# A change to a kernel

A Trainium2 kernel in raw Bass. Each change is traced through the code before it is run; then its result is given, and at the end why.

## The inputs

From the reference program:

~~~python
kernel_name = 'mk_decoder_preln_d1_seqx_r4_030a76'
~~~

The reference program's inputs, by name, type and shape:

~~~text
x: float32 [8, 256, 256]
ctx_1024: float32 [8, 77, 256]
L0_attn_Wq: float32 [256, 256]
L0_attn_Wk: float32 [256, 256]
L0_attn_Wv: float32 [256, 256]
L0_attn_Wo: float32 [256, 256]
L0_xattn_Wq: float32 [256, 256]
L0_xattn_bq: float32 [256]
L0_xattn_Wk: float32 [256, 256]
L0_xattn_bk: float32 [256]
L0_xattn_Wv: float32 [256, 256]
L0_xattn_bv: float32 [256]
L0_xattn_Wo: float32 [256, 256]
L0_xattn_bo: float32 [256]
L0_ffn_w1: float32 [1024, 256]
L0_ffn_conv_w: float32 [1024, 1, 3]
L0_ffn_conv_b: float32 [1024]
L0_ffn_w2: float32 [256, 1024]
~~~

## The kernel

This version passes the check below. Parts that the changes do not touch are left out, as marked.

~~~python
from contextlib import ExitStack
import concourse.bass as bass
from concourse import mybir
ALU = mybir.AluOpType
ACT = mybir.ActivationFunctionType
AX = mybir.AxisListType
F32 = mybir.dt.float32
BF16 = mybir.dt.bfloat16
P = 128
NB, T, D = 8, 256, 256
TT = T // P
DK = D // P
NH, HD = 16, 16
# ... lines 14 to 17 left out
G = 4
NG = NH // G
CH = G * TT * T
# ... lines 21 to 30 left out
N_OPS = 10
B_USES = 5
# ... lines 33 to 37 left out
F_USES = 9
def layer(nc, x, ctxT, wqk, wv, wo, xwq, xbq, xwkv, xbkv, xwo, xbo, w1, cw, cb, w2, ident_d, sums_d, qk_s, norm_s, rec_s, x_s, out):
    with ExitStack() as stack:
# ... lines 41 to 81 left out
        U = sb("U", [P, NG, CH])
        S = sb("S", [P, 2, CH])
        OT = sb("OT", [P, NG, T])
# ... lines 85 to 91 left out
        EZ = place0[:, :].rearrange("p (j l d) -> p j l d", j=G, l=8)
        CT = sb("CT", [P, DK, NS])
        place1 = sb("place1", [P, NG * T])
# ... lines 95 to 99 left out
        EX = sb("EX", [NS, 2, G, T])
# ... lines 101 to 114 left out
        EZR = sb("EZR", [P, 2, 4, G])
# ... lines 116 to 123 left out
        zrow = sb("zrow", [P, T])
        pD = [ps("pD0"), ps("pD1")]
        pR = [ps("pR0"), ps("pR1")]
        pO, pB = ps("pO"), ps("pB")
# ... lines 128 to 133 left out
        b_full, b_read, b_sq = sem("b_full"), sem("b_read"), sem("b_sq")
        b_h, b_sub, b_m, b_l = sem("b_h"), sem("b_sub"), sem("b_m"), sem("b_l")
        b_split, n_op, n_split, b_packs, v_put = sem("b_split"), sem("n_op"), sem("n_split"), sem("b_packs"), sem("v_put")
        a_R, a_D, a_rm, a_u = sem("a_R"), sem("a_D"), sem("a_rm"), sem("a_u")
        a_s, a_r, a_sum, a_ln, a_w = sem("a_s"), sem("a_r"), sem("a_sum"), sem("a_ln"), sem("a_w")
        a_pv, a_ot, a_t1, a_rec, a_z, a_t2, a_zT = (sem(s) for s in ("a_pv", "a_ot", "a_t1", "a_rec", "a_z", "a_t2", "a_zT"))
        a_y, a_x1, x1_loaded = sem("a_y"), sem("a_x1"), sem("x1_loaded")
        f_full, f_read, x2_kept = sem("f_full"), sem("f_read"), sem("x2_kept")
# ... lines 142 to 153 left out
        def due(count):
            return not isinstance(count, int) or count > 0
# ... lines 156 to 160 left out
        F_X, F_S, F_H, F_MT, F_Z, F_O = 0, 1, 2, 6, 7, 8
        def in_turn(count, n):
            return min(n + count, NB) if isinstance(n, int) else n + count
# ... lines 164 to 180 left out
        def sp_load_x(sp, n):
            if due(2 * n):
                sp.wait_ge(ln_xn["B"], 2 * n)
                settle(sp)
            if due(B_USES * n):
                sp.wait_ge(b_full, B_USES * n)
                settle(sp)
            sp.dma_start(XL[:, :, :], x_v[n]).then_inc(x_loaded, 16)
        def sp_qk_parts(sp, n):
# ... lines 190 to 200 left out
        def sp_norm_parts(sp, n):
            sp.wait_ge(n_op, N_OPS * (n + 1))
            settle(sp)
            sp.dma_start(norm_s.rearrange("i r t -> r i t"), N3s[:, :, 0, :]).then_inc(n_split, 16)
            for s, slots in enumerate((Q_SLOTS, K_SLOTS)):
                for i, part in enumerate(slots):
                    sp.dma_start(rec_s[s, i].rearrange("v h t -> h v t"), N3s[32 * s:32 * s + NH, part, 1:3, :]).then_inc(rec_split, 16)
        def sp_packs(sp, n):
# ... lines 209 to 228 left out
        def sp_load_x1(sp, n):
            if due(n):
                sp.wait_ge(a_x1, n)
                settle(sp)
            sp.dma_start(XR[:, :, :], x_v[n]).then_inc(x1_loaded, 16)
        def sp_load_ctx(sp, n):
            if due(PER * (n - 1) + U_KV // 2 + 1):
                sp.wait_ge(e_full[0], PER * (n - 1) + U_KV // 2 + 1)
                settle(sp)
            sp.dma_start(CT[:, :, :], ctxT[n].rearrange("(k p) s -> p k s", p=P)).then_inc(ct_loaded, 16)
        def sp_x_packs(sp, n):
# ... lines 240 to 254 left out
        def sp_max(sp, n):
            sp.wait_ge(e_mp, 4 * (n + 1))
            settle(sp)
            for i in range(3):
                sp.dma_start(QXT[NORM + i:NORM + i + 1, :, :], MS[:, i, :]).then_inc(e_max, 16)
# ... lines 260 to 266 left out
        def sp_store(sp, n):
            sp.wait_ge(f_out, n + 1)
            settle(sp)
            sp.wait_ge(f_read, F_USES * (n + 1))
            settle(sp)
            sp.dma_start(out_v[n], X2F[:, :, :]).then_inc(f_stored, 16)
# ... lines 273 to 288 left out
        def dve_normalise(v, s, n):
            (src, dst), (_, mv, _, rs) = ln_io[s], ln_sb[s]
            v.wait_ge(ln_rs[s], n + 1)
            if s == "B":
                if due(B_USES * n):
                    v.wait_ge(b_full, B_USES * n)
            for tt in range(TT):
                v.tensor_scalar(dst[:, tt, :], src[:, tt, :], mv[:, tt, 0:1], rs[:, tt:tt + 1],
                                ALU.subtract, ALU.mult).then_inc(ln_xn[s], 1)
        def pe_transpose_x(pe, bank, src):
            for tt in range(TT):
                for k in range(DK):
                    last = pe.transpose(bank[:, k * T + tt * P:k * T + (tt + 1) * P], src[:, tt, k * P:(k + 1) * P], ident[:, :])
            return last
        def pe_b_xT(pe, n):
            pe.wait_ge(ln_xn["B"], 2 * (n + 1))
            if due(B_USES * n):
# ... lines 306 to 313 stand in the diff
            if due(2 * n + s):
                pe.wait_ge(b_sq, 2 * n + s)
            for o in range(DK):
                for k in range(DK):
                    c = s * D + o * P
                    last = pe.matmul(pB[:, o * T:(o + 1) * T], Wqk[:, k, c:c + P], BxnT[:, k, :], start=(k == 0), stop=(k == DK - 1))
            last.then_inc(b_full, 1)
        def pe_b_v(pe, n):
            pe.wait_ge(b_read, B_USES * n + 3)
            pe.wait_ge(b_sq, 2 * n + 2)
            for tt in range(TT):
# ... lines 325 to 327 left out
        def pe_b_sums(pe, n):
            pe.wait_ge(b_read, B_USES * n + 4)
# ... lines 330 to 333 left out
        def act_b_xT(a, n):
            a.wait_ge(b_full, B_USES * n + 1)
            a.activation(BxnT[:, :, :].rearrange("p k t -> p (k t)"), pB[:, :], ACT.Copy).then_inc(b_read, 1)
        def act_b_qk(a, n, s):
            a.wait_ge(b_full, B_USES * n + 2 + s)
            if s == 0 and due(2 * n):
                a.wait_ge(b_l, 2 * n)
            a.activation(QK[:, s].rearrange("p k t -> p (k t)"), pB[:, :], ACT.Copy).then_inc(b_read, 1)
            sq = (XL, Bxn)[s]
            a.activation(sq[:, :, :].rearrange("p t d -> p (t d)"), pB[:, :], ACT.Square).then_inc(b_sq, 1)
        def act_b_v(a, n):
            a.wait_ge(b_full, B_USES * n + 4)
            if due(n):
                a.wait_ge(v_put, n)
            a.activation(Vn[:, :, :, :].rearrange("p t h d -> p (t h d)"), pB[:, :], ACT.Copy).then_inc(b_read, 1)
# ... lines 349 to 352 left out
        def dve_split_h(v, n):
            for s in range(2):
                v.wait_ge(b_read, B_USES * n + 2 + s)
                if s == 0:
                    if due(32 * n):
                        v.wait_ge(b_split, 32 * n)
                v.tensor_copy(qk_part(s, 0), qk_rest(s)).then_inc(b_h, 1)
        def pool_split_rest(g, n):
            for s in range(2):
                g.wait_ge(b_h, 2 * n + 1 + s)
                g.tensor_tensor(qk_rest(s), qk_rest(s), qk_part(s, 0), ALU.subtract).then_inc(b_sub, 1)
        def dve_split_m(v, n):
            for s in range(2):
                v.wait_ge(b_sub, 2 * n + 1 + s)
                v.tensor_copy(qk_part(s, 1), qk_rest(s)).then_inc(b_m, 1)
        def pool_split_l(g, n):
            for s in range(2):
                g.wait_ge(b_m, 2 * n + 1 + s)
                g.tensor_tensor(qk_part(s, 2), qk_rest(s), qk_part(s, 1), ALU.subtract).then_inc(b_l, 1)
        def dve_norm_terms(v, n):
            base = N_OPS * n
            v.wait_ge(b_full, B_USES * (n + 1))
            if due(base):
                v.wait_ge(n_op, base)
            v.tensor_copy(N3[:, 0, :], pB[0:NROWS, 0:T]).then_inc(n_op, 1)
            v.tensor_scalar(Nb[:, :], pB[0:NROWS, 0:T], -1.0, 1.0, ALU.mult, ALU.add).then_inc(b_read, 1)
            v.wait_ge(b_read, B_USES * (n + 1))
            v.tensor_scalar(N3[:, 1, :], Nb[:, :], TINY, None, ALU.max).then_inc(n_op, 1)
            v.tensor_scalar(N3[:, 2, :], Nb[:, :], -TINY, None, ALU.min).then_inc(n_op, 1)
            v.wait_ge(n_op, base + 3)
            v.reciprocal(N3[:, 1:3, :], N3[:, 1:3, :]).then_inc(n_op, 1)
            v.wait_ge(n_op, base + 4)
            for i, sign in ((1, ALU.is_ge), (2, ALU.is_lt)):
                v.scalar_tensor_tensor(out=N3[32:NROWS, i, :], in0=Nb[32:NROWS, :], scalar=0.0, in1=N3[32:NROWS, i, :],
                                       op0=sign, op1=ALU.mult).then_inc(n_op, 1)
            v.wait_ge(n_op, base + 6)
            full = N3[:, :, :].rearrange("p v t -> p (v t)")
            part = [N3s[:, i].rearrange("p v t -> p (v t)") for i in range(3)]
            if due(16 * n):
                v.wait_ge(n_split, 16 * n)
            v.tensor_copy(part[0], full).then_inc(n_op, 1)
            v.wait_ge(n_op, base + 7)
            v.tensor_tensor(full, full, part[0], ALU.subtract).then_inc(n_op, 1)
            v.wait_ge(n_op, base + 8)
            v.tensor_copy(part[1], full).then_inc(n_op, 1)
            v.wait_ge(n_op, base + 9)
            v.tensor_tensor(part[2], full, part[1], ALU.subtract).then_inc(n_op, 1)
        def pe_scores(pe, n, h):
# ... lines 401 to 413 left out
        def dve_u(v, n, h):
# ... lines 415 to 419 left out
            if h % G == 0:
                if due(NG * (n - 1) + h // G + 1):
                    v.wait_ge(a_pv, NG * (n - 1) + h // G + 1)
            v.wait_ge(a_rm, NH * n + h + 1)
            v.scalar_tensor_tensor(out=U[:, h // G, (h % G) * 512:(h % G + 1) * 512], in0=pD[h % 2][:, :], scalar=0.0,
                                   in1=RM[:, h % 2, :], op0=ALU.max, op1=ALU.mult).then_inc(a_u, 1)
        def act_root(a, n, c):
            a.wait_ge(a_u, NH * n + G * (c + 1))
            if due(NG * n + c - 1):
                a.wait_ge(a_sum, NG * n + c - 1)
            a.activation(S[:, c % 2, :], U[:, c, :], ACT.Sqrt).then_inc(a_s, 1)
        def act_root1(a, n, c):
            a.wait_ge(a_s, NG * n + c + 1)
            a.activation(U[:, c, :], U[:, c, :], ACT.Sqrt, bias=1.0).then_inc(a_r, 1)
        def pool_sum(g, n, c):
            g.wait_ge(a_r, NG * n + c + 1)
            g.tensor_tensor(U[:, c, :], S[:, c % 2, :], U[:, c, :], ALU.add).then_inc(a_sum, 1)
        def act_weights(a, n, c):
            a.wait_ge(a_sum, NG * n + c + 1)
            a.activation(U[:, c, :], U[:, c, :], ACT.Ln).then_inc(a_ln, 1)
            a.wait_ge(a_ln, NG * n + c + 1)
            a.activation(U[:, c, :], U[:, c, :], ACT.Exp, scale=-2.0).then_inc(a_w, 1)
        def pool_put_v(g, n):
            g.wait_ge(b_read, B_USES * n + 4)
            if due(NG * n):
                g.wait_ge(a_pv, NG * n)
            settle(g)
            for tt in range(TT):
                last = g.tensor_copy(V[:, tt, :, 0:HD], Vn[:, tt])
            last.then_inc(v_put, 1)
        def pe_pv(pe, n, c):
            pe.wait_ge(a_w, NG * n + c + 1)
            if c == 0:
                pe.wait_ge(v_put, n + 1)
                if due(n):
                    pe.wait_ge(a_x1, n)
            if c >= 2:
                if due(NG * n + c - 1):
                    pe.wait_ge(a_ot, NG * n + c - 1)
            w = U[:, c, :].rearrange("p (h k t) -> p h k t", h=G, k=TT)
            for j in range(G):
                for kt in range(TT):
                    last = pe.matmul(pO[32 * j:32 * (j + 1), (c % 2) * T:(c % 2 + 1) * T], V[:, kt, G * c + j, :], w[:, j, kt, :],
                                     start=(kt == 0), stop=(kt == TT - 1))
            last.then_inc(a_pv, 1)
        def act_ot(a, n, c):
            a.wait_ge(a_pv, NG * n + c + 1)
            if c == 0:
                if due(n):
                    a.wait_ge(a_y, n)
            a.activation(OT[:, c, :], pO[:, (c % 2) * T:(c % 2 + 1) * T], ACT.Copy).then_inc(a_ot, 1)
        def pe_back(pe, n, tt):
            pe.wait_ge(a_ot, NG * (n + 1))
            if due(2 * n + tt):
                pe.wait_ge(a_z, 2 * n + tt)
            for g in range(NG):
# ... lines 476 to 566 left out
        def pe_e_max(pe, n):
            pe.wait_ge(e_packs, 16 * 2 * SLOTS * (n + 1))
            for i in range(6):
                tt, (h0, h1) = i // 3, MGROUPS[i % 3]
                u = U_MAX + i
                if due(fills(n, u) - 1):
                    pe.wait_ge(e_read[u % 2], fills(n, u) - 1)
                for h in range(h0, h1):
                    last = pe.matmul(pE[u % 2][:, (h - h0) * NS:(h - h0 + 1) * NS], QXT[0:NORM, h, tt * P:(tt + 1) * P], KXT[0:NORM, h, 0:NS], start=True, stop=True)
                last.then_inc(e_full[u % 2], 1)
# ... lines 577 to 585 left out
        def pe_e_maxT(pe, n):
            pe.wait_ge(e_read[(U_MAX + 4) % 2], fills(n, U_MAX + 4))
            pe.wait_ge(e_read[(U_MAX + 5) % 2], fills(n, U_MAX + 5))
            for tt in range(TT):
                last = pe.transpose(pE[U_NM % 2][0:NH, tt * P:(tt + 1) * P], NM[:, tt, :], ident[:, :])
            last.then_inc(e_full[U_NM % 2], 1)
# ... lines 592 to 607 left out
        def pe_e_scores(pe, n, p):
# ... lines 609 to 618 left out
        def act_e_exp(a, n, p):
            a.wait_ge(e_full[U_ST[p] % 2], fills(n, U_ST[p]))
            bank = pE[U_ST[p] % 2]
            if p == 0:
                if due(fills(n - 1, U_PV[1])):
                    a.wait_ge(e_full[U_PV[1] % 2], fills(n - 1, U_PV[1]))
            if p == 4:
                a.wait_ge(e_full[U_PV[0] % 2], fills(n, U_PV[0]))
            dst = EX[:, (p // 2) % 2, 2 * (p % 2):2 * (p % 2) + 2, :].rearrange("p h t -> p (h t)")
            a.activation(dst, bank[0:NS, :], ACT.Exp, scale=HD ** -0.5).then_inc(e_read[U_ST[p] % 2], 1)
        def pe_e_pv(pe, n, i):
            u = U_PV[i]
            if due(fills(n, u) - 1):
                pe.wait_ge(e_read[u % 2], fills(n, u) - 1)
            pe.wait_ge(e_read[(u - 1) % 2], fills(n, u - 1))
            pe.wait_ge(e_vx, n + 1)
            for g in range(2):
                for j in range(G):
                    last = pe.matmul(pE[u % 2][32 * j:32 * (j + 1), g * T:(g + 1) * T], VX[:, G * (2 * i + g) + j, :], EX[:, g, j, :], start=True, stop=True)
            last.then_inc(e_full[u % 2], 1)
        def act_e_ox(a, n, i):
            a.wait_ge(e_full[U_PV[i] % 2], fills(n, U_PV[i]))
            bank = pE[U_PV[i] % 2]
            for g in range(2):
                dst = OX[:, :, :].rearrange("p l (b g a) -> p a b l g", b=2, g=NG)[:, :, :, :, 2 * i + g]
                last = a.activation(dst, bank[:, g * T:(g + 1) * T].rearrange("p (a b l) -> p a b l", b=2, l=8), ACT.Copy)
            last.then_inc(e_read[U_PV[i] % 2], 1)
        def pe_e_back(pe, n, i):
            u = U_T1 + i
            if due(fills(n, u) - 1):
                pe.wait_ge(e_read[u % 2], fills(n, u) - 1)
            if i == 0:
                if due(PER * n + U_PV[1] // 2 + 1):
                    pe.wait_ge(e_read[U_PV[1] % 2], PER * n + U_PV[1] // 2 + 1)
            for l in range(4):
                last = pe.transpose(pE[u % 2][:, l * P:(l + 1) * P], OX[:, 4 * i + l, :], ident[:, :])
            last.then_inc(e_full[u % 2], 1)
        def dve_e_normed(v, n, i):
# ... lines 657 to 659 left out
            o = bank[:, :].rearrange("p (l j c) -> p l j c", l=4, j=G)
            v.reciprocal(EZR[:, i], o[:, :, :, HD]).then_inc(e_rec, 1)
            v.wait_ge(e_rec, 2 * n + i + 1)
            for j in range(G):
# ... lines 664 to 666 left out
        def pe_e_forth(pe, n):
# ... lines 668 to 672 left out
            for j in range(G):
                last = pe.transpose(pE[u % 2][:, j * P:(j + 1) * P], EZ[:, j].rearrange("p l d -> p (l d)"), ident[:, :])
            last.then_inc(e_full[u % 2], 1)
        def act_e_zT(a, n):
            u = U_T2
            a.wait_ge(e_full[u % 2], fills(n, u))
            for k in range(DK):
                dst = OXT[:, k, :].rearrange("p (g j a) -> p j g a", g=NG, j=G)
                src = pE[u % 2][:, :].rearrange("p (j b g a) -> p b j g a", j=G, b=DK, g=NG)[:, k]
# ... lines 682 to 701 left out
            b = 8 * n + 4 * i
            v.tensor_scalar(ac[:, i, :], am[:, i, :], 1e-5, None, ALU.max).then_inc(f_q, 1)
            v.wait_ge(f_q, b + 1)
            v.reciprocal(rc[:, i, :], ac[:, i, :]).then_inc(f_q, 1)
            v.wait_ge(f_q, b + 2)
            v.tensor_scalar(sc[:, i, :], rc[:, i, :], 127.0, None, ALU.mult).then_inc(f_q, 1)
            v.tensor_scalar(iv[:, i, :], ac[:, i, :], wmean[:, i:i + 1], 1.0 / 127.0, ALU.mult, ALU.mult).then_inc(f_q, 1)
        def dve_f_quant(v, n):
            v.wait_ge(ln_xn["F"], 2 * (n + 1))
            v.tensor_reduce(am[:, 0, :], FXn[:, :, :], AX.X, ALU.max, apply_absolute_value=True).then_inc(f_am, 1)
# ... lines 712 to 717 stand in the diff
                v.tensor_scalar(FXn[:, tt, :], FXn[:, tt, :], sc[:, 0, tt:tt + 1], ROUND, ALU.mult, ALU.add).then_inc(f_t, 1)
        def pe_f_xT(pe, n):
            if due(F_USES * n + F_X):
                pe.wait_ge(f_read, F_USES * n + F_X)
            pe.wait_ge(b_read, B_USES * in_turn(4, n))
            pe.wait_ge(n_op, N_OPS * (in_turn(4, n) - 1) + 1)
            pe.wait_ge(f_t, 2 * (n + 1))
            pe_transpose_x(pe, pB, FXn).then_inc(f_full, 1)
        def act_f_xT(a, n):
            a.wait_ge(f_full, F_USES * n + F_X + 1)
            a.activation(XQT[:, :, :].rearrange("p k t -> p (k t)"), pB[:, :], ACT.Identity, bias=minus_round[:, :]).then_inc(f_read, 1)
        def pe_f_spread(pe, n, u, dg):
            pe.wait_ge(f_dg, 4 * n + dg)
            if due(F_USES * n + u):
                pe.wait_ge(f_read, F_USES * n + u)
            pe.matmul(pB[:, 0:T], ones[:, :], DG[:, :, :], start=True, stop=True).then_inc(f_full, 1)
        def act_f_row(a, n, u, row):
            a.wait_ge(f_full, F_USES * n + u + 1)
            a.activation(row[:, :], pB[:, 0:T], ACT.Copy).then_inc(f_read, 1)
        def pe_f_h(pe, n, i):
            if i == 0:
                pe.wait_ge(f_read, F_USES * n + F_X + 1)
            u = F_H + i
            if due(F_USES * n + u):
                pe.wait_ge(f_read, F_USES * n + u)
# ... lines 743 to 745 left out
            last.then_inc(f_full, 1)
        def dve_f_h(v, n, i):
            v.wait_ge(f_read, F_USES * n + F_S + 1)
            v.wait_ge(f_full, F_USES * n + F_H + i + 1)
            if i == 0:
                v.memset(HC[:, :, 0:T + 2:T + 1], 0.0).then_inc(f_edge, 1)
            v.tensor_tensor(HC[:, 2 * i:2 * i + 2, 1:T + 1], pB[:, :].rearrange("p (c t) -> p c t", c=2),
                            srow[:, :].unsqueeze(1).broadcast_to([P, 2, T]), ALU.mult).then_inc(f_read, 1)
        def act_f_conv(a, n, i):
            a.wait_ge(f_read, F_USES * n + F_H + i + 1)
            for c in range(2 * i, 2 * i + 2):
                a.activation(Y[:, c, :], HC[:, c, 1:T + 1], ACT.Identity, bias=CB[:, c:c + 1], scale=CW[:, c, 1:2]).then_inc(f_c0, 1)
        def dve_f_conv(v, n, i):
# ... lines 759 to 763 left out
            for c in range(2 * i, 2 * i + 2):
                v.wait_ge(f_c1, NC * n + c + 1)
                v.scalar_tensor_tensor(out=Y[:, c, :], in0=HC[:, c, 2:T + 2], scalar=CW[:, c, 2:3], in1=Y[:, c, :],
                                       op0=ALU.mult, op1=ALU.add).then_inc(f_c2, 1)
        def act_f_silu(a, n):
            a.wait_ge(f_c2, NC * (n + 1))
            y = Y[:, :, :].rearrange("p c t -> p (c t)")
            a.activation(y, y, ACT.Silu).then_inc(f_g, 1)
        def dve_f_hmax(v, n):
            v.wait_ge(f_g, n + 1)
# ... lines 774 to 779 stand in the diff
                last = pe.transpose(pB[:, tt * P:(tt + 1) * P], hmax[:, tt * P:(tt + 1) * P], ident[:, :])
            last.then_inc(f_full, 1)
        def dve_f_quant2(v, n):
            v.wait_ge(f_full, F_USES * n + F_MT + 1)
            v.tensor_reduce(am[:, 1, :], pB[:, 0:T].rearrange("p (t c) -> p t c", t=TT), AX.X, ALU.max).then_inc(f_read, 1)
            v.wait_ge(f_read, F_USES * n + F_MT + 1)
            dve_scale(v, n, 1)
            v.wait_ge(f_q, 8 * n + 8)
            v.wait_ge(f_full, F_USES * n + F_S + 1)
            for tt in range(TT):
                v.tensor_scalar(DG[:, tt, :], ident[:, :], sc[:, 1, tt:tt + 1], None, ALU.mult).then_inc(f_dg, 1)
        def pool_f_z(g, n):
            g.wait_ge(f_read, F_USES * n + F_Z + 1)
            g.wait_ge(f_hmax, n + 1)
            g.tensor_tensor(Y[:, :, :], Y[:, :, :], zrow[:, :].unsqueeze(1).broadcast_to([P, NC, T]), ALU.mult).then_inc(f_z, 1)
        def dve_f_zq(v, n):
            v.wait_ge(f_z, n + 1)
            v.tensor_scalar(ZQ[:, :, :].rearrange("p c t -> p (c t)"), Y[:, :, :].rearrange("p c t -> p (c t)"), ROUND, ROUND, ALU.add, ALU.subtract).then_inc(f_zq, 1)
        def pe_f_out(pe, n):
            pe.wait_ge(f_zq, n + 1)
            if due(F_USES * n + F_O):
                pe.wait_ge(f_read, F_USES * n + F_O)
            for tt in range(TT):
                for c in range(NC):
                    last = pe.matmul(pB[:, tt * D:(tt + 1) * D], ZQ[:, c, tt * P:(tt + 1) * P], W2[:, c, :], start=(c == 0), stop=(c == NC - 1))
            last.then_inc(f_full, 1)
        def dve_f_out(v, n):
            v.wait_ge(x2_kept, 16 * (n + 1))
            v.wait_ge(f_full, F_USES * n + F_O + 1)
            for tt in range(TT):
                v.scalar_tensor_tensor(out=X2F[:, tt, :], in0=pB[:, tt * D:(tt + 1) * D], scalar=iv[:, 1, tt:tt + 1],
                                       in1=X2F[:, tt, :], op0=ALU.mult, op1=ALU.add).then_inc((f_out, f_read)[tt], 1)
        def live(n):
            return not isinstance(n, int) or 0 <= n < NB
        block = stack.enter_context(nc.Block())
        @block.sync
        def _(sp):
            sp_constants(sp)
# ... lines 818 to 844 stand in the diff
            for b in range(-1, 4):
# ... lines 846 to 852 stand in the diff
        def _(g):
            g.memset(ones[:, :], 1.0).then_inc(c_set, 1)
            g.memset(halves[:, :], -0.5).then_inc(c_set, 1)
            g.memset(VX[:, :, HD:32], 1.0).then_inc(c_set, 1)
            g.memset(V[:, :, :, HD:32], 1.0).then_inc(c_set, 1)
            for count, (block, value) in enumerate(((QT[NORM:KD, :, :], 1.0), (KT[NORM:KD, :, :], 1.0), (KXT[NORM:KM, :, :], 1.0),
                                                    (XS[:, :, :, :], 0.0), (minus_round[:, :], -ROUND))):
                g.wait_ge(c_set, 4 + count)
                g.memset(block, value).then_inc(c_set, 1)
            g.wait_ge(c_set, 9)
# ... lines 863 to 869 stand in the diff
                    pool_sum(g, nA, 0)
                if live(nE):
                    pool_rstd(g, "E", nE)
                if live(nF):
                    pool_rstd(g, "F", nF)
                if live(nB):
                    pool_split_rest(g, nB)
                if live(nA):
                    pool_sum(g, nA, 1)
                if live(nB):
                    pool_split_l(g, nB)
                if live(nA):
# ... lines 882 to 898 stand in the diff
            a.wait_ge(consts, N_CONST)
# ... lines 900 to 911 stand in the diff
                    act_zT(a, tA)
# ... lines 913 to 965 stand in the diff
            v.wait_ge(wstage, 32)
            for i in range(2):
                v.tensor_reduce(wsum[:, i:i + 1], U[:, i, :], AX.X, ALU.add, apply_absolute_value=True).then_inc(w_abs, 1)
            v.wait_ge(w_tot, 1)
            v.tensor_scalar(wmean[:, :], pB[:, 0:2], 1.0 / (D * FH), 1e-5, ALU.mult, ALU.max).then_inc(w_mean, 1)
            v.wait_ge(w_mean, 1)
            v.reciprocal(wrec[:, :], wmean[:, :]).then_inc(w_rec, 1)
            v.wait_ge(w_rec, 1)
            for i, w in ((0, W1[:, :, :].rearrange("p k o -> p (k o)")), (1, W2[:, :, :].rearrange("p k o -> p (k o)"))):
                v.tensor_scalar(S[:, i, :], U[:, i, :], wrec[:, i:i + 1], ROUND, ALU.mult, ALU.add).then_inc(w_q, 1)
                v.wait_ge(w_q, 3 * i + 1)
                v.tensor_scalar(S[:, i, :], S[:, i, :], ROUND, -1.0, ALU.subtract, ALU.max).then_inc(w_q, 1)
                v.wait_ge(w_q, 3 * i + 2)
                v.tensor_scalar(w, S[:, i, :], 1.0, None, ALU.min).then_inc(w_q, 1)
            v.wait_ge(consts, N_CONST)
            wk = Wqk[:, :, D:2 * D]
            v.tensor_scalar(wk, wk, -2.0, None, ALU.mult).then_inc(wk_scaled, 1)
            v.wait_ge(w_q, 6)
# ... lines 984 to 990 stand in the diff
                    for i in range(2):
# ... lines 992 to 997 stand in the diff
                if live(tE):
                    dve_x2(v, tE)
                if live(tA):
                    dve_x1(v, tA)
                if live(nE):
                    dve_moments(v, "E", nE, a_x1, nE + 1)
                if live(nF):
                    dve_moments(v, "F", nF, e_read[U_Y % 2], x2_made(nF))
                if live(nE):
                    dve_normalise(v, "E", nE)
                if live(nB):
# ... lines 1009 to 1047 stand in the diff
            pe.wait_ge(c_set, 9)
            pe.wait_ge(w_abs, 2)
            pe.matmul(pB[:, 0:2], ones[:, :], wsum[:, :], start=True, stop=True).then_inc(w_tot, 1)
            pe.wait_ge(wk_scaled, 1)
            pe.wait_ge(w_mean, 1)
# ... lines 1053 to 1062 stand in the diff
                    pe_b_xT(pe, nB)
                if live(tA):
                    pe_back(pe, tA, 1)
                if live(tE):
                    pe_e_forth(pe, tE)
                if live(tA):
                    pe_forth(pe, tA)
                if live(nB):
                    pe_b_qk(pe, nB, 0)
                if live(tE):
                    pe_e_y(pe, tE)
                if live(tA):
                    pe_y(pe, tA)
                if live(nB):
                    pe_b_qk(pe, nB, 1)
                    pe_b_v(pe, nB)
# ... lines 1079 to 1115 stand in the diff
    import numpy as _np
    import concourse.bacc as _bacc
    from concourse import mybir as _mybir
    from concourse.bass_utils import run_bass_kernel_spmd as _run
    g = {k: _np.asarray(v) for k, v in inputs.items()}
    ident = _np.eye(128, dtype=_np.float32)
    sums = _np.zeros((128, 2, 2, 32), _np.float32)
    for f in range(256):
        sums[f % 128, f // 128, :, f // 16] = (1.0, 0.25)
    data = {
        "x": g["x"],
# ... lines 1127 to 1154 left out
~~~

## The check

Each version is built for the chip and then run in the instruction-level simulator with its race detector on. The run must end, and the outputs must be finite and agree with the reference within bounds. A version can fail by a data race, a semaphore race, a deadlock, NaN or inf, wrong values, a read of memory that it has not written, or a refusal by the build. The simulator fills memory that was never written with NaN and refuses most reads of bytes that still belong to an earlier tile.

## Change 1, to the kernel above

~~~diff
--- before.py
+++ after.py
@@ -306,8 +306,8 @@
                 pe.wait_ge(b_read, B_USES * n)
             if due(N_OPS * n):
                 pe.wait_ge(n_op, N_OPS * n)
-            if due(F_USES * (n - 3)):
-                pe.wait_ge(f_read, F_USES * (n - 3))
+            if due(F_USES * (n - 4) + F_MT):
+                pe.wait_ge(f_read, F_USES * (n - 4) + F_MT)
             pe_transpose_x(pe, pB, Bxn).then_inc(b_full, 1)
         def pe_b_qk(pe, n, s):
             pe.wait_ge(b_read, B_USES * n + 1 + s)
@@ -712,6 +712,8 @@
             v.wait_ge(f_am, n + 1)
             dve_scale(v, n, 0)
             v.wait_ge(f_q, 8 * n + 4)
+            if due(F_USES * (n - 1) + F_Z + 1):
+                v.wait_ge(f_full, F_USES * (n - 1) + F_Z + 1)
             for tt in range(TT):
                 v.tensor_scalar(DG[:, tt, :], ident[:, :], iv[:, 0, tt:tt + 1], None, ALU.mult).then_inc(f_dg, 1)
             for tt in range(TT):
@@ -774,6 +776,8 @@
             v.tensor_reduce(hmax[:, :], Y[:, :, :].rearrange("p c t -> p t c"), AX.X, ALU.max, apply_absolute_value=True).then_inc(f_hmax, 1)
         def pe_f_hmaxT(pe, n):
             pe.wait_ge(f_hmax, n + 1)
+            pe.wait_ge(b_read, B_USES * in_turn(5, n))
+            pe.wait_ge(n_op, N_OPS * (in_turn(5, n) - 1) + 1)
             if due(F_USES * n + F_MT):
                 pe.wait_ge(f_read, F_USES * n + F_MT)
             for tt in range(TT):
@@ -818,27 +822,27 @@
             sp.wait_ge(c_set, 9)
             def body(b):
                 nB, nA, nE, nF = b + 1, b, b - 1, b - 2
-                tA, tE = b - 1, b - 2
+                tA, tE, tF = b - 1, b - 2, b - 3
+                if live(nB):
+                    sp_qk_parts(sp, nB)
+                if live(nE):
+                    sp_x_packs(sp, nE)
+                if live(nB):
+                    sp_norm_parts(sp, nB)
+                if live(nE):
+                    sp_max(sp, nE)
+                if live(nB):
+                    sp_packs(sp, nB)
+                if live(tA) and live(nA):
+                    sp_load_x1(sp, nA)
+                if live(nB + 1):
+                    sp_load_x(sp, nB + 1)
+                if live(nE) and live(nA):
+                    sp_load_ctx(sp, nA)
+                if live(tF):
+                    sp_store(sp, tF)
                 if live(tE):
                     sp_keep_x2(sp, tE)
-                if live(tA) and live(tA + 1):
-                    sp_load_x1(sp, tA + 1)
-                if live(nB):
-                    sp_qk_parts(sp, nB)
-                if live(nE):
-                    sp_x_packs(sp, nE)
-                if live(nB):
-                    sp_norm_parts(sp, nB)
-                if live(nE):
-                    sp_max(sp, nE)
-                if live(nB):
-                    sp_packs(sp, nB)
-                if live(nB + 1):
-                    sp_load_x(sp, nB + 1)
-                if live(nE) and live(nE + 1):
-                    sp_load_ctx(sp, nE + 1)
-                if live(nF):
-                    sp_store(sp, nF)
             sp_load_x(sp, 0)
             sp_load_x1(sp, 0)
             sp_load_ctx(sp, 0)
@@ -846,7 +850,7 @@
                 body(b)
             with sp.Fori(4, NB - 2) as b:
                 body(b)
-            for b in range(NB - 2, NB + 2):
+            for b in range(NB - 2, NB + 3):
                 body(b)
             sp.wait_ge(f_stored, 16 * NB)
         @block.gpsimd
@@ -863,7 +867,7 @@
             g.wait_ge(consts, N_CONST)
             def body(b):
                 nB, nA, nE, nF = b + 1, b, b - 1, b - 2
-                tA, tE = b - 1, b - 2
+                tA, tE, tF = b - 1, b - 2, b - 3
                 if live(nB):
                     pool_rstd(g, "B", nB)
                 if live(nA):
@@ -882,17 +886,17 @@
                     pool_sum(g, nA, 2)
                 if live(nE):
                     pool_x1b(g, nE)
+                if live(tF):
+                    pool_f_z(g, tF)
                 if live(nA):
                     pool_sum(g, nA, 3)
-                if live(nF):
-                    pool_f_z(g, nF)
                 if live(nB):
                     pool_put_v(g, nB)
             for b in range(-1, 4):
                 body(b)
             with g.Fori(4, NB - 2) as b:
                 body(b)
-            for b in range(NB - 2, NB + 2):
+            for b in range(NB - 2, NB + 3):
                 body(b)
         @block.scalar
         def _(a):
@@ -900,12 +904,14 @@
             a.wait_ge(c_set, 9)
             def body(b):
                 nB, nA, nE, nF = b + 1, b, b - 1, b - 2
-                tA, tE = b - 1, b - 2
+                tA, tE, tF = b - 1, b - 2, b - 3
+                a.preload_act_table(ACT.Sqrt)
+                if live(nA):
+                    act_root(a, nA, 0)
                 if live(nB):
                     act_b_xT(a, nB)
-                a.preload_act_table(ACT.Sqrt)
-                if live(nA):
-                    act_root(a, nA, 0)
+                if live(nA):
+                    act_root1(a, nA, 0)
                 if live(tE):
                     act_e_zT(a, tE)
                 if live(tA):
@@ -913,53 +919,76 @@
                 if live(nB):
                     act_b_qk(a, nB, 0)
                 if live(nA):
-                    act_root1(a, nA, 0)
+                    act_root(a, nA, 1)
                 if live(nB):
                     act_b_qk(a, nB, 1)
-                if live(nA):
-                    act_root(a, nA, 1)
-                if live(nB):
                     act_b_v(a, nB)
+                if live(nA):
+                    act_root1(a, nA, 1)
                 if live(nE):
                     act_e_xT(a, nE)
                 if live(nA):
-                    act_root1(a, nA, 1)
+                    act_root(a, nA, 2)
                 if live(nE):
                     act_e_bias(a, nE)
+                if live(nA):
+                    act_root1(a, nA, 2)
+                if live(tF):
+                    act_f_row(a, tF, F_Z, zrow)
+                if live(nA):
+                    act_root(a, nA, 3)
+                    act_root1(a, nA, 3)
+                a.preload_act_table_set("natural_log_exp_and_others")
+                if live(nA):
+                    act_weights(a, nA, 0)
                 if live(nF):
                     act_f_xT(a, nF)
                     act_f_row(a, nF, F_S, srow)
                 if live(nA):
-                    act_root(a, nA, 2)
-                    act_root1(a, nA, 2)
-                if live(nF):
-                    for i in range(2):
-                        act_f_conv(a, nF, i)
-                if live(nA):
-                    act_root(a, nA, 3)
-                    act_root1(a, nA, 3)
-                if live(nF):
-                    for i in range(2, 4):
-                        act_f_conv(a, nF, i)
+                    act_weights(a, nA, 1)
+                if live(nE):
+                    act_e_exp(a, nE, 0)
+                    act_e_exp(a, nE, 1)
+                if live(nA):
+                    act_ot(a, nA, 0)
+                if live(nF):
+                    act_f_conv(a, nF, 0)
+                if live(nA):
+                    act_weights(a, nA, 2)
+                if live(nE):
+                    act_e_exp(a, nE, 2)
+                    act_e_exp(a, nE, 3)
+                if live(nA):
+                    act_ot(a, nA, 1)
+                if live(nE):
+                    act_e_ox(a, nE, 0)
+                if live(nF):
+                    act_f_conv(a, nF, 1)
+                if live(nA):
+                    act_weights(a, nA, 3)
+                if live(nE):
+                    act_e_exp(a, nE, 4)
+                    act_e_exp(a, nE, 5)
+                if live(nF):
+                    act_f_conv(a, nF, 2)
+                if live(nA):
+                    act_ot(a, nA, 2)
+                if live(nF):
+                    act_f_conv(a, nF, 3)
+                if live(nE):
+                    act_e_exp(a, nE, 6)
+                    act_e_exp(a, nE, 7)
+                if live(nA):
+                    act_ot(a, nA, 3)
+                if live(nE):
+                    act_e_ox(a, nE, 1)
+                if live(nF):
                     act_f_silu(a, nF)
-                a.preload_act_table_set("natural_log_exp_and_others")
-                for c in range(NG):
-                    if live(nA):
-                        act_weights(a, nA, c)
-                    if c == 0 and live(nF):
-                        act_f_row(a, nF, F_Z, zrow)
-                    if live(nE):
-                        for p in range(2 * c, 2 * c + 2):
-                            act_e_exp(a, nE, p)
-                        if c % 2 == 1:
-                            act_e_ox(a, nE, c // 2)
-                    if live(nA):
-                        act_ot(a, nA, c)
             for b in range(-1, 4):
                 body(b)
             with a.Fori(4, NB - 2) as b:
                 body(b)
-            for b in range(NB - 2, NB + 2):
+            for b in range(NB - 2, NB + 3):
                 body(b)
         @block.vector
         def _(v):
@@ -984,7 +1013,7 @@
             v.wait_ge(c_set, 9)
             def body(b):
                 nB, nA, nE, nF = b + 1, b, b - 1, b - 2
-                tA, tE = b - 1, b - 2
+                tA, tE, tF = b - 1, b - 2, b - 3
                 if live(nB):
                     dve_moments(v, "B", nB, x_loaded, 16 * (nB + 1))
                 if live(tE):
@@ -992,6 +1021,8 @@
                         dve_e_normed(v, tE, i)
                 if live(nB):
                     dve_normalise(v, "B", nB)
+                if live(tF):
+                    dve_f_hmax(v, tF)
                 if live(tA):
                     for tt in range(TT):
                         dve_normed(v, tA, tt)
@@ -1009,39 +1040,51 @@
                     dve_split_h(v, nB)
                 if live(nF):
                     dve_normalise(v, "F", nF)
-                    dve_f_quant(v, nF)
+                if live(tF):
+                    dve_f_quant2(v, tF)
                 if live(nE):
                     dve_e_bias(v, nE)
                     dve_e_split(v, nE)
                 if live(nB):
                     dve_split_m(v, nB)
+                if live(nF):
+                    dve_f_quant(v, nF)
+                if live(nB):
                     dve_norm_terms(v, nB)
-                if live(nF):
-                    for i in range(1):
-                        dve_f_h(v, nF, i)
                 if live(nE):
                     dve_e_max(v, nE)
                     dve_e_max_split(v, nE)
-                if live(nF):
-                    for i in range(1, 4):
-                        dve_f_h(v, nF, i)
-                        dve_f_conv(v, nF, i - 1)
+                if live(tF):
+                    dve_f_zq(v, tF)
+                    dve_f_out(v, tF)
+                if live(nB):
+                    for h in range(0, 4):
+                        dve_u(v, nB, h)
+                if live(nF):
+                    dve_f_h(v, nF, 0)
+                    dve_f_h(v, nF, 1)
+                    dve_f_conv(v, nF, 0)
+                if live(nB):
+                    for h in range(4, 8):
+                        dve_u(v, nB, h)
+                if live(nF):
+                    dve_f_h(v, nF, 2)
+                    dve_f_conv(v, nF, 1)
+                if live(nB):
+                    for h in range(8, 12):
+                        dve_u(v, nB, h)
+                if live(nF):
+                    dve_f_h(v, nF, 3)
+                    dve_f_conv(v, nF, 2)
                     dve_f_conv(v, nF, 3)
-                    dve_f_hmax(v, nF)
-                    dve_f_quant2(v, nF)
-                for c in range(NG):
-                    if live(nB):
-                        for h in range(G * c, G * c + G):
-                            dve_u(v, nB, h)
-                    if c == 1 and live(nF):
-                        dve_f_zq(v, nF)
-                    if c == 2 and live(nF):
-                        dve_f_out(v, nF)
+                if live(nB):
+                    for h in range(12, 16):
+                        dve_u(v, nB, h)
             for b in range(-1, 4):
                 body(b)
             with v.Fori(4, NB - 2) as b:
                 body(b)
-            for b in range(NB - 2, NB + 2):
+            for b in range(NB - 2, NB + 3):
                 body(b)
         @block.tensor
         def _(pe):
@@ -1053,10 +1096,10 @@
             pe.wait_ge(w_q, 6)
             def body(b):
                 nB, nA, nE, nF = b + 1, b, b - 1, b - 2
-                tA, tE = b - 1, b - 2
+                tA, tE, tF = b - 1, b - 2, b - 3
                 if live(tE):
-                    for i in range(2):
-                        pe_e_back(pe, tE, i)
+                    pe_e_back(pe, tE, 0)
+                    pe_e_back(pe, tE, 1)
                 if live(tA):
                     pe_back(pe, tA, 0)
                 if live(nB):
@@ -1079,37 +1122,79 @@
                     pe_b_sums(pe, nB)
                 if live(nE):
                     pe_e_xT(pe, nE)
+                if live(tF):
+                    pe_f_hmaxT(pe, tF)
+                if live(nE):
                     pe_e_proj(pe, nE)
+                if live(tF):
+                    pe_f_spread(pe, tF, F_Z, 4)
+                if live(nE):
+                    pe_e_max(pe, nE)
+                    pe_e_maxT(pe, nE)
+                if live(tF):
+                    pe_f_out(pe, tF)
                 if live(nF):
                     pe_f_xT(pe, nF)
                     pe_f_spread(pe, nF, F_S, 2)
+                if live(nA):
+                    pe_pv(pe, nA, 0)
+                if live(nF):
                     pe_f_h(pe, nF, 0)
-                if live(nE):
-                    pe_e_max(pe, nE)
-                    pe_e_maxT(pe, nE)
-                if live(nF):
-                    for i in range(1, 4):
-                        pe_f_h(pe, nF, i)
-                    pe_f_hmaxT(pe, nF)
-                    pe_f_spread(pe, nF, F_Z, 4)
-                for c in range(NG):
-                    if live(nA):
-                        pe_pv(pe, nA, c)
-                    for i in range(2):
-                        if live(nE):
-                            pe_e_scores(pe, nE, 2 * c + i)
-                        if live(nB):
-                            for h in range(G * c + 2 * i, G * c + 2 * i + 2):
-                                pe_scores(pe, nB, h)
-                    if c % 2 == 1 and live(nE):
-                        pe_e_pv(pe, nE, c // 2)
-                    if c == 2 and live(nF):
-                        pe_f_out(pe, nF)
+                if live(nB):
+                    pe_scores(pe, nB, 0)
+                    pe_scores(pe, nB, 1)
+                if live(nA):
+                    pe_pv(pe, nA, 1)
+                if live(nB):
+                    pe_scores(pe, nB, 2)
+                    pe_scores(pe, nB, 3)
+                if live(nE):
+                    pe_e_scores(pe, nE, 0)
+                    pe_e_scores(pe, nE, 1)
+                if live(nF):
+                    pe_f_h(pe, nF, 1)
+                if live(nB):
+                    pe_scores(pe, nB, 4)
+                    pe_scores(pe, nB, 5)
+                if live(nA):
+                    pe_pv(pe, nA, 2)
+                if live(nB):
+                    pe_scores(pe, nB, 6)
+                    pe_scores(pe, nB, 7)
+                if live(nE):
+                    pe_e_scores(pe, nE, 2)
+                    pe_e_scores(pe, nE, 3)
+                    pe_e_pv(pe, nE, 0)
+                if live(nF):
+                    pe_f_h(pe, nF, 2)
+                if live(nB):
+                    pe_scores(pe, nB, 8)
+                    pe_scores(pe, nB, 9)
+                if live(nA):
+                    pe_pv(pe, nA, 3)
+                if live(nB):
+                    pe_scores(pe, nB, 10)
+                    pe_scores(pe, nB, 11)
+                if live(nE):
+                    pe_e_scores(pe, nE, 4)
+                    pe_e_scores(pe, nE, 5)
+                if live(nF):
+                    pe_f_h(pe, nF, 3)
+                if live(nB):
+                    pe_scores(pe, nB, 12)
+                    pe_scores(pe, nB, 13)
+                if live(nE):
+                    pe_e_scores(pe, nE, 6)
+                    pe_e_scores(pe, nE, 7)
+                    pe_e_pv(pe, nE, 1)
+                if live(nB):
+                    pe_scores(pe, nB, 14)
+                    pe_scores(pe, nB, 15)
             for b in range(-1, 4):
                 body(b)
             with pe.Fori(4, NB - 2) as b:
                 body(b)
-            for b in range(NB - 2, NB + 2):
+            for b in range(NB - 2, NB + 3):
                 body(b)
 _OUT = (8, 256, 256)
 def kernel(**inputs):
~~~

### Trace

1. The hunks, in order.
- `pe_b_xT`: the wait on `f_read` before PSUM bank `pB` is overwritten drops from `F_USES * (n - 3)` to `F_USES * (n - 4) + F_MT`.
- `dve_f_quant`: a new `f_full` wait before the write of `DG`.
- `pe_f_hmaxT`: two new waits, `b_read >= B_USES * in_turn(5, n)` and `n_op >= N_OPS * (in_turn(5, n) - 1) + 1`.
- SP body: `tF = b - 3`; loads of `XR`, `CT` and the stores are reordered, and `sp_store` takes `tF`. The last loop runs one trip more, on every engine.
- Pool body: `pool_f_z` takes `tF` and moves before `pool_sum(…, 3)`.
- ACT body: roots, weights, exps, convs and `act_ot` are interleaved; `act_f_row(F_Z)` takes `tF`.
- DVE body: `dve_f_hmax`, `dve_f_quant2`, `dve_f_zq`, `dve_f_out` take `tF`; `dve_f_quant` moves after `dve_split_m`; `dve_u` is spread out.
- PE body: `pe_f_hmaxT`, the `F_Z` spread and `pe_f_out` take `tF`, before `pe_f_xT(nF)`.

2. `pe_b_xT` count. In body b, `nB = b + 1`. The previous body issued, for item b-3 = nB-4, uses X, S, H0 to H3: six reads, giving f_read = 9*(nB-4)+6. F_MT = 6, so the wait asks for exactly this. nB = 3 gives -3, not due, and no F use precedes it. nB = 4 gives 6, from body 2 (nF = 0). nB = 7 gives 33. Closed by `F_X, F_S, F_H, F_MT, F_Z, F_O = 0, 1, 2, 6, 7, 8`.

3. Order of F uses. Body b issues MT, Z, O of item b-3, then X to H3 of item b-2. The sequence over bodies is still X(n) … H3(n), MT(n), Z(n), O(n), X(n+1), so the counted waits on `f_read` keep their meaning. `pe_f_xT(n)` waits for 9n reads, the O of item n-1 issued just above it. This holds.

4. `DG` reuse. `dve_f_quant(n)` overwrites `DG` while the Z spread of item n-1 may be reading it. The added wait is f_full >= 9(n-1)+8, the Z matmul's own increment (X is 1, Z is 8). It orders the write. For n = 0 it is -1, not due. The data order holds; whether that wait can always be met depends on the chain in step 5.

5. The new waits in `pe_f_hmaxT(n)`. Body b has n = b-3, so in_turn(5, n) = min(b+2, 8): all items up to nB = b+1 must be finished in `pB`. As protection of the bank this is the right target. Who supplies the last counts? The b_read increments per item are `act_b_xT` (1), `act_b_qk` twice (2, 3), `act_b_v` (4), and the fifth is in `dve_norm_terms`: `v.tensor_scalar(Nb[:, :], pB[0:NROWS, 0:T], -1.0, 1.0, ALU.mult, ALU.add).then_inc(b_read, 1)`. That function's own `v.wait_ge(b_read, B_USES * (n + 1))` right after confirms it supplies the last of the five. The `n_op` target N_OPS*(b+1)+1 is also the first increment of `dve_norm_terms(nB)`. Both therefore need VectorE to reach `dve_norm_terms(nB)` in the same body.

6. Where does VectorE stand? The new DVE order is: `dve_split_h(nB)`, `dve_normalise("F", nF)`, `dve_f_quant2(v, tF)`, `dve_e_bias`/`dve_e_split`, `dve_split_m(nB)`, `dve_f_quant(nF)`, then `dve_norm_terms(v, nB)`. The first line of `dve_f_quant2` is `v.wait_ge(f_full, F_USES * n + F_MT + 1)`. Who gives that count? The MT increment at the end of `pe_f_hmaxT`, `last.then_inc(f_full, 1)`.

7. Numbers for the first body with both items live, b = 3: nB = 4, nF = 1, tF = 0.
- f_full before the body: body 2 ran X, S, H0..H3 of item 0, so 6.
- b_read: items 0 to 3 give 20; ACT can raise it to 24 with xT, q, k, v of item 4.
- n_op: items 0 to 3 give 40.
- PE at `pe_f_hmaxT(0)`: waits b_read >= 5*5 = 25 and n_op >= 10*4+1 = 41.
- VectorE at `dve_f_quant2(0)`: waits f_full >= 7.
PE cannot issue the transpose that makes f_full 7 until VectorE runs `dve_norm_terms(4)`; VectorE cannot reach that until f_full is 7.

8. Could another increment break the cycle? Other f_full increments are in the F spread, `pe_f_xT`, `pe_f_h` and `pe_f_out`; in body 3 all of them follow `pe_f_hmaxT(0)` in PE's own stream, behind its blocked wait. A surplus in b_read would also not help: n_op 41 still comes only from the `N3[:, 0, :]` copy in `dve_norm_terms(4)`. ACT's next items cannot supply either. A wait in an engine's in-order stream cannot be passed by later instructions, the Trainium skill describing VectorE's queue as strict FIFO and TensorE as reordering only weight loads, not matmuls past waits. The cycle is closed on every schedule.

9. Was the old order free of this? Formerly `dve_norm_terms` came before `dve_f_h`, `dve_f_hmax` and `dve_f_quant2`, so the MT read waited for nothing later on VectorE. The new placement of `dve_f_quant2` before `dve_norm_terms`, together with the added waits, makes the cycle.

10. Does anything fail before body 3? In bodies -1 to 2 tF is not live, so none of the split F tail runs. F of item 0 starts in body 2. On ACT, `act_f_conv(0, 0)` waits for `dve_f_h(0)`, which follows `dve_u` 0 to 3; those need a_pv of `pe_pv(nA, 0)`, fed by `act_weights(nA, 0)`, issued earlier on ACT. `pe_pv(nA, 2)` needs `act_ot(nA, 0)`, issued before that conv, and `act_weights(nA, 2)`, reachable after it. That trip runs through.

11. Buffers under the new ACT order: `act_root(c)` writes `S[:, c % 2]` after a_sum >= NG*n+c-1, the sum of chunk c-2; `act_root1(c)` waits its a_s; `act_ot(0)` keeps its a_y wait. `EX` reuse keeps the e_full waits in `act_e_exp`. No race appears here.

12. SP: `sp_load_x1(nA)` waits a_x1 >= b, set by item b-1, whose dependence does not run through SP's later lines shown. `sp_keep_x2(tE)` now follows `sp_store(tF)`; `dve_f_out(tF)` needs x2_kept 16*(b-2), supplied by the previous body's keep. Some bodies here are left out, so nothing further is claimed.

13. Weighing: the pB counts, `DG` order and F use order hold. The fault met first is in body 3, before the Fori loop: PE in `pe_f_hmaxT(0)` and VectorE in `dve_f_quant2(0)` wait on each other for ever, independent of timing. The forecast is a deadlock.

Verdict before the run: it deadlocks (chance of passing: 2 in 100).

### Result

The version failed with a data race.

~~~text
PsumBankConflict: PSUM bank conflict (core 0): PE WRITE(pO) and the earlier Activation READ(pO) both use PSUM bank 4, partitions 0-31, and nothing orders them: the earlier instruction is Activation instruction #25 and engine PE is only synchronized with Activation instructions through #24.
Prior Instruction I-1285 : ACT Activation wait:S[a_pv]>=1 out=[dt.float32@OT_set:[[1024, 128], [1, 256]]] in=[dt.float32@pO_set:[[512, 128], [1, 256]], 0, 1, 0] func=ActivationFunctionType.Copy  update:S[a_ot]++1
Current Instruction I-4725 :  PE Matmult wait:S[a_w]>=2 out=[dt.float32@pO_set+256:[[512, 32], [1, 256]]] in=[dt.float32@U_set+2048:[[8192, 128], [1, 256]], dt.float32@V_set+128:[[1024, 128], [1, 32]]] start_tensor_calc=True stop_tensor_calc=False tile_size=(128, 32) tile_position=(0, 0) 
~~~

## Trying a fix

`pe_pv(0, 1)` waits for `a_w` 2 and writes `pO`, bank 4, partitions 0-31, while `act_ot(0, 0)`, Activation #25, still reads that bank's other half. `act_weights` 1 now precedes `act_ot` 0 on ACT, so `a_w` covers only #24. Chunks 2 and 3 wait for `a_ot` of chunk c-2, one short. Each chunk from 1 needs `a_ot >= NG * n + c`; chunk 0 has `a_x1`. Those waits would close cycles through exps whose scores follow on PE, so each `act_ot` must precede its exp pair. The run stopped before the deadlock of steps 5 to 8: `dve_norm_terms` must precede `dve_f_quant2`. It must likely precede `dve_e_bias` and `dve_e_split` too, since `pe_e_proj` follows `pe_f_hmaxT`. Placing it before `dve_f_quant2` supplies both and keeps PE's order.

~~~diff
--- before.py
+++ after.py
@@ -454,7 +454,6 @@
                 if due(n):
                     pe.wait_ge(a_x1, n)
-            if c >= 2:
-                if due(NG * n + c - 1):
-                    pe.wait_ge(a_ot, NG * n + c - 1)
+            if c >= 1:
+                pe.wait_ge(a_ot, NG * n + c)
             w = U[:, c, :].rearrange("p (h k t) -> p h k t", h=G, k=TT)
             for j in range(G):
@@ -947,18 +946,16 @@
                 if live(nA):
                     act_weights(a, nA, 1)
+                    act_ot(a, nA, 0)
                 if live(nE):
                     act_e_exp(a, nE, 0)
                     act_e_exp(a, nE, 1)
-                if live(nA):
-                    act_ot(a, nA, 0)
                 if live(nF):
                     act_f_conv(a, nF, 0)
                 if live(nA):
                     act_weights(a, nA, 2)
+                    act_ot(a, nA, 1)
                 if live(nE):
                     act_e_exp(a, nE, 2)
                     act_e_exp(a, nE, 3)
-                if live(nA):
-                    act_ot(a, nA, 1)
                 if live(nE):
                     act_e_ox(a, nE, 0)
@@ -967,4 +964,5 @@
                 if live(nA):
                     act_weights(a, nA, 3)
+                    act_ot(a, nA, 2)
                 if live(nE):
                     act_e_exp(a, nE, 4)
@@ -972,6 +970,4 @@
                 if live(nF):
                     act_f_conv(a, nF, 2)
-                if live(nA):
-                    act_ot(a, nA, 2)
                 if live(nF):
                     act_f_conv(a, nF, 3)
@@ -1041,4 +1037,6 @@
                 if live(nF):
                     dve_normalise(v, "F", nF)
+                if live(nB):
+                    dve_norm_terms(v, nB)
                 if live(tF):
                     dve_f_quant2(v, tF)
@@ -1050,6 +1048,4 @@
                 if live(nF):
                     dve_f_quant(v, nF)
-                if live(nB):
-                    dve_norm_terms(v, nB)
                 if live(nE):
                     dve_e_max(v, nE)
~~~

Every `pO` write from chunk 1 on now follows the preceding chunk's read, and no `act_ot` stands behind an exp whose scores come after the PE instruction that needs it. `dve_norm_terms` can supply `b_read` 25 and `n_op` 41 before `dve_f_quant2` waits. The printed queues then show no cycle. The remaining risk lies in left-out waits of the projection, scores and `sp_keep_x2`, and in a further race that the early stop hid; a pass is somewhat likelier than not. Chance of passing: 62 in 100.

The patched version passed the check.

The run confirms that the patched version passes the simulator's check; it was not run on a chip. The `a_ot` wait cures the race. Exps 0 to 5 now each follow one `pO` read more on ScalarE than in change 1, and `dve_f_quant2` follows all of `dve_norm_terms`. "each `act_ot` must precede its exp pair" is too wide: `act_ot(a, nA, 3)` rightly stays after exps 6 and 7. The `pe_e_proj` link guessed at left-out lines; no run tested the `dve_norm_terms` move alone.

## Why change 1 failed

In the starting kernel `act_ot(a, nA, c)` stood before the next chunk's `act_weights`, so the Exp that admitted the next `pe_pv` came after the read on ScalarE.

The rule is the Trainium skill's PSUM page: two engines that access one bank and quadrant at the same time collide even at disjoint columns. The page measured TensorE writes against ScalarE reads raising `PSUM_COLLISION`, so overlap on a chip harms the run; this kernel was not run there.

The trace in hindsight. Step 11 went wrong: "No race appears here." It checked `S`, `EX` and the `a_s` and `a_y` waits but never asked which engine reads bank `pO` while `pe_pv` writes it. Step 10 asked whether anything fails before body 3 but checked only that waits can be met, and went from `pe_pv(nA, 0)` to `pe_pv(nA, 2)`; its answer misses the conflict that stops the run in body 0.

Step 13's "The fault met first is in body 3" is therefore false.

The deadlock traced in steps 5 to 8 recounts correctly by the printed code, but no run shows it: the race stopped the failing version earlier. The patched version does not have it, since `dve_norm_terms(v, nB)`, which supplies both counts, comes before `dve_f_quant2(v, tF)`.

To carry over. When a reorder moves a PSUM read past the instruction whose semaphore admits the next matmul, recheck every chunk by bank and quadrant, including chunks with disjoint columns and no wait on the read itself. Do this for the first trips before following a later fault.
